# A change to a kernel

A Trainium2 kernel in raw Bass. Each change is traced through the code before it is run; then its result is given, and at the end why.

## The inputs

The reference program's inputs, by name, type and shape:

~~~text
x: float32 [16, 128, 1024]
ctx_4096: float32 [16, 128, 1024]
g_xattn: float32 [2]
g_ffn: float32 [2]
L0_xattn_Wq: float32 [1024, 1024]
L0_xattn_bq: float32 [1024]
L0_xattn_Wk: float32 [1024, 1024]
L0_xattn_bk: float32 [1024]
L0_xattn_Wv: float32 [1024, 1024]
L0_xattn_bv: float32 [1024]
L0_xattn_interference: float32 [16, 4, 4]
L0_xattn_amp: float32 [1]
L0_xattn_Wo: float32 [1024, 1024]
L0_xattn_bo: float32 [1024]
L0_ffn_W: float32 [1024, 1024]
L0_ffn_bias: float32 [1024]
L0_ffn_A: float32 [16, 16, 1024]
L0_ffn_Bf: float32 [16, 1024, 16]
L0_ffn_coeffs: float32 [16]
L0_ffn_scales: float32 [16]
L1_xattn_Wq: float32 [128, 128]
L1_xattn_bq: float32 [128]
L1_xattn_Wk: float32 [128, 128]
L1_xattn_bk: float32 [128]
L1_xattn_Wv: float32 [128, 128]
L1_xattn_bv: float32 [128]
L1_xattn_Wo: float32 [128, 128]
L1_xattn_bo: float32 [128]
L1_ffn_weight: float32 [1024, 1024]
L1_ffn_bias: float32 [1024]
L1_ffn_centroids: float32 [64, 1024]
L1_ffn_assignments: int32 [1024]
~~~

## The kernel

This version passes the check below. Parts that the changes do not touch are left out, as marked.

~~~python
from contextlib import ExitStack
import numpy as np
import concourse.bass as bass
from concourse import mybir
F32 = mybir.dt.float32
F32R = mybir.dt.float32r
BF16 = mybir.dt.bfloat16
I32 = mybir.dt.int32
ALU = mybir.AluOpType
ACT = mybir.ActivationFunctionType
X = mybir.AxisListType.X
P = 128
B = 16
D = 1024
NC = D // P
TOK = B * P
M = 4
HD = 16
HP = 32
UH = 8
NU = D // (UH * HD)
WIN, PADL = 16, 8
TSTEP = P - WIN + 1
NT1 = 9
# ... lines 25 to 31 stand in the diff
    return t + START + 1 - depth
def t_range(i):
    if i == 0:
# ... lines 35 to 40 stand in the diff
    def __init__(self, nc):
        super().__init__()
        self.nc, self.sems = nc, []
        self.callback(self.clear)
    def clear(self):
        self.nc.clear_and_free_semaphores(self.sems)
        self.nc.all_engine_barrier()
def scope(nc, ctx):
    def sb(name, shape, dt=F32):
        return ctx.enter_context(nc.sbuf_tensor(name, shape, dt))
    def ps(name, shape, dt=F32):
        return ctx.enter_context(nc.psum_tensor(name, shape, dt))
    def sem(name):
        ctx.sems.append(nc.alloc_semaphore(name=name))
        return ctx.sems[-1]
    return sb, ps, sem
def begin(eng, *sems):
    for s in sems:
        eng.sem_inc(s, START)
def one_ahead(eng, turns, first, second, started=False):
    if not started:
        first(0, 0)
    with eng.Fori(0, turns // 2 - 1) as i:
# ... lines 64 to 69 left out
def setup(nc, e):
    with Stage(nc) as ctx:
        sb, ps, sem = scope(nc, ctx)
        rep_mask = sb("rep_mask", [P, P])
        perm = sb("perm", [P, P])
        coef = sb("coef", [P, NC, M])
        amp = sb("amp", [P, 1])
        coefs = sb("coefs", [P, NC, M])
        tmp = sb("tmp", [P, NC, P])
# ... lines 79 to 87 stand in the diff
        def _(sp):
            for dst, src in ((e.ident[:], e.i["ident"]), (rep_mask[:], e.i["rep_mask"]), (perm[:], e.i["perm"]),
                             (coef[:], e.i["coef"]), (amp[:], rep(e.i["amp"])),
# ... lines 91 to 96 stand in the diff
            act.activation(e.gate[:], graw[:], ACT.Tanh).then_inc(gate, 1)
        @block.vector
        def _(dve):
            dve.wait_ge(ld, 160)
            dve.tensor_copy(bvr[:], bv[:].unsqueeze(2).to_broadcast([P, NC, P]))
            dve.tensor_scalar(coefs[:], coef[:], amp[:, 0:1], 0.1, ALU.mult, ALU.mult).then_inc(vec, 1)
            dve.wait_ge(vec, 1)
            axm = lambda a: a.rearrange("p (a x m) -> p a x m", a=2, m=2)
            for c in range(NC):
                co = coefs[:, c, :].rearrange("p (m a) -> p a m", a=2).unsqueeze(2).to_broadcast([P, 2, 32, 2])
                dve.tensor_tensor(axm(tmp[:, c, :]), axm(rep_mask[:]), co, ALU.mult).then_inc(vec, 1)
            for c in range(NC):
                dve.wait_ge(vec, 2 + c)
                dve.tensor_tensor(e.fold[:, c, :], tmp[:, c, :], perm[:], ALU.add).then_inc(folded, 1)
# ... lines 111 to 116 left out
            dve.wait_ge(gate, 1)
        @block.tensor
        def _(pe):
            for c in range(NC):
                pe.wait_ge(folded, c + 1)
                pe.matmul(pb[:, 0, 2 * c:2 * c + 2], e.fold[:, c, :], bqk[:, :, c], start=True, stop=True,
                          skip_group_check=True)
                m = pe.matmul(pv[:, c // 4, c % 4 * P:(c % 4 + 1) * P], bvr[:, c, :], e.fold[:, c, :],
                              start=True, stop=True, skip_group_check=True)
            m.then_inc(pe_done, 1)
class FoldedWeight:
    def __init__(self, nc, ctx, e, name, src, scale=1.0, share=None, raw=None):
        sb, ps, sem = scope(nc, ctx)
        self.e, self.src, self.scale = e, src, scale
# ... lines 131 to 138 left out
        self.loaded = [sem(f"{name}_loaded{k}") for k in range(RAW)]
# ... lines 140 to 142 left out
    def load(self, sp):
        w = self.src.rearrange("(o p) c -> o p c", p=P)
        with sp.Fori(0, NC // RAW) as i:
            for k in range(RAW):
                sp.wait_ge(self.folded, free(self.base + RAW * i + k, RAW))
# ... lines 148 to 160 left out
    def _views(self, i, k, h, banks):
        v = banks[:, 2 * (k % 2) + h, :].rearrange("p (c o) -> p c o", c=4)
        at = (slice(None), slice(4 * h, 4 * h + 4), bass.ts(RAW * i + k, P))
        return v, self.hi[at], self.lo[at]
    def split_hi(self, act, banks):
        if not self.base:
            begin(act, self.hi_done)
        with act.Fori(0, NC // RAW) as i:
            for k in range(RAW):
                act.wait_ge(self.folded, done(self.base + RAW * i + k))
                for h in range(2):
                    v, hi, _ = self._views(i, k, h, banks)
# ... lines 173 to 188 left out
        sb, ps, sem = scope(nc, ctx)
        self.src, self.lowrank, self.raw, self.a, self.bt = src, lowrank, raw, a, bt
# ... lines 191 to 198 left out
        self.summed = sem(f"{name}_summed")
    def load_lowrank(self, sp):
        a, bt, co, sc = self.lowrank
        for dst, src in ((self.ce[:, 0, :], co), (self.ce[:, 1, :], sc),
                         (self.bt, bt.rearrange("(k p) n -> p k n", p=P)),
                         (self.a, a.rearrange("(k p) n -> p k n", p=P))):
# ... lines 205 to 252 left out
        sb, ps, sem = scope(nc, ctx)
# ... lines 254 to 257 left out
        self.mark = sb(f"{name}_mark", [P, 1])
# ... lines 259 to 284 left out
class Norm:
    def __init__(self, nc, ctx, name):
        sb, ps, sem = scope(nc, ctx)
# ... lines 288 to 292 left out
        self.mark = sb(f"{name}_mark", [P, 1])
# ... lines 294 to 307 left out
    def run(self, dve, t, k, src, dst):
# ... lines 309 to 315 left out
        dve.tensor_scalar(self.veps[:, k:k + 1], self.mv[:, k, 1:2], 1e-5, None, ALU.add).then_inc(self.step, 1)
        dve.wait_ge(self.root, t + 2)
        return dve.tensor_scalar(dst, src, self.mv[:, k, 0:1], self.rstd[:, k:k + 1], ALU.subtract, ALU.mult)
def project_q(nc, e):
    G = B // 2
    with Stage(nc) as ctx:
        sb, ps, sem = scope(nc, ctx)
        w = FoldedWeight(nc, ctx, e, "wq", e.i["Wq0"], QS)
        ln = Norm(nc, ctx, "qln")
        xin = sb("q_xin", [P, 4, D]); xn = sb("q_xn", [P, 2, D])
        xt = [sb("q_xt_hi", [P, 2, NC, 2 * P], F32R), sb("q_xt_lo", [P, 2, NC, 2 * P], F32R)]
        out = [sb("q_out_hi", [P, 2, 2, NC, P], F32R), sb("q_out_lo", [P, 2, 2, NC, P], F32R)]
        tb = ps("q_tb", [P, 4, 512]); qb = ps("q_qb", [P, 4, 512])
        x_in = [sem(f"q_x_in{k}") for k in range(4)]
        normed = sem("q_normed"); turned = sem("q_turned"); xhi = sem("q_xhi"); xlo = sem("q_xlo")
        mm = sem("q_mm"); qhi = sem("q_qhi"); qlo = sem("q_qlo")
        q_out = [sem(f"q_q_out{s}") for s in range(2)]
        block = ctx.enter_context(nc.Block())
        by_batch = lambda a: a.rearrange("p (b t) -> p b t", b=2)
        @block.sync
        def _(sp):
            begin(sp, *q_out)
            def load(g, s, i):
                for k in range(2):
                    sp.wait_ge(normed, free(2 * g + k, 4))
                    sp.dma_start(xin[:, 2 * s + k, :], e.i["x"][2 * g + k]).then_inc(x_in[2 * s + k], 16)
            def store(g, s, i):
                sp.wait_ge(qlo, done(NC * g + NC - 1))
# ... lines 344 to 350 stand in the diff
            load(1, 1, 0)
            staggered(sp, G, 2, [(2, load), (0, store)], started=(load,))
            for k in range(2):
                sp.wait_ge(q_out[k], 64 * (G // 2) + START)
        @block.gpsimd
        def _(pool):
            ln.pool(pool, G)
        @block.vector
        def _(dve):
            begin(dve, normed, xlo, qlo)
            def normalise(g, s, i):
                for k in range(2):
                    dve.wait_ge(x_in[2 * s + k], 16 * i + 16)
                    dve.wait_ge(turned, free(2 * g + k))
                    ln.run(dve, 2 * g + k, k, xin[:, 2 * s + k, :], xn[:, k, :]).then_inc(normed, 1)
            def turned_lo(g, s, i):
                for k in range(2):
                    dve.wait_ge(xhi, done(2 * g + k))
                    for h in range(2):
                        at = (slice(None), s, slice(4 * h, 4 * h + 4), slice(k * P, (k + 1) * P))
                        a = dve.tensor_tensor(xt[1][at], tb[:, 2 * k + h, :].rearrange("p (c t) -> p c t", c=4),
                                              xt[0][at].bitcast(F32), ALU.subtract)
                    a.then_inc(xlo, 1)
            def outputs(g, s, first):
                for o in range(first, first + NC // 2):
                    dve.wait_ge(qhi, done(NC * g + o))
                    dve.scalar_tensor_tensor(out[1][:, s, :, o, :], by_batch(qb[:, o % 4, 0:2 * P]),
                                             e.bqf[:, o:o + 1], out[0][:, s, :, o, :].bitcast(F32),
                                             ALU.add, ALU.subtract).then_inc(qlo, 1)
# ... lines 380 to 382 left out
        def _(act):
            begin(act, xhi, qhi)
            def turned_hi(g, s, i):
                for k in range(2):
                    act.wait_ge(turned, done(2 * g + k))
# ... lines 388 to 390 left out
                    a.then_inc(xhi, 1)
            def outputs(g, s, i, first):
                if first == 0:
                    act.wait_ge(q_out[s], 64 * i + START)
                for o in range(first, first + NC // 2):
                    act.wait_ge(mm, done(NC * g + o))
# ... lines 397 to 401 left out
        def _(pe):
            begin(pe, turned, mm)
            def weights():
                w.fold(pe, qb)
                w.ready(pe)
            def turn(g, s, i):
                for k in range(2):
                    pe.wait_ge(normed, done(2 * g + k))
                    pe.wait_ge(xlo, free(2 * g + k))
                    for c in range(NC):
                        m = pe.transpose(tb[:, 2 * k + c // 4, c % 4 * P:(c % 4 + 1) * P],
                                         xn[:, k, c * P:(c + 1) * P], e.ident[:])
                    m.then_inc(turned, 1)
            def product(g, s, first):
                pe.wait_ge(xlo, done(2 * g + 1))
                for o in range(first, first + NC // 2):
                    pe.wait_ge(qlo, free(NC * g + o, 4))
                    three_passes(pe, qb[:, o % 4, 0:2 * P],
                                 lambda x, c: (w.hi, w.lo)[x][:, c, o * P:(o + 1) * P],
                                 lambda y, c: xt[y][:, s, c, :], range(NC)).then_inc(mm, 1)
            staggered(pe, G, 2, [(0, lambda g, s, i: product(g, s, 0)), (1, turn),
                                 (0, lambda g, s, i: product(g, s, NC // 2))], between=weights)
def project_kv(nc, e):
    G = B // 2
    with Stage(nc) as ctx:
        sb, ps, sem = scope(nc, ctx)
# ... lines 428 to 433 left out
        k_lo = sb("kv_k_lo", [P, 2, NC, P], F32R)
        k_hi = raw[:, 2:4, :].rearrange("p b (o t) -> p b o t", o=NC).bitcast(F32R)
        kb = ps("kv_kb", [P, 4, 512]); vb = ps("kv_vb", [P, 4, 512])
        c_in = sem("kv_c_in"); chi = sem("kv_chi"); clo = sem("kv_clo"); mm = sem("kv_mm")
        khi = sem("kv_khi"); klo = sem("kv_klo"); vmm = sem("kv_vmm"); vdone = sem("kv_vdone")
        k_out = sem("kv_k_out"); v_out = [sem(f"kv_v_out{s}") for s in range(2)]
        block = ctx.enter_context(nc.Block())
        ctx_t = e.i["ctxT"].rearrange("(c p) t -> p c t", p=P)
        by_batch = lambda a: a.rearrange("p (b t) -> p b t", b=2)
        @block.sync
        def _(sp):
            begin(sp, k_out, *v_out)
            def load(g, s, i):
                sp.wait_ge(clo, free(g, 1))
                sp.dma_start(cin[:], ctx_t[:, :, bass.ts(g, 2 * P)]).then_inc(c_in, 16)
# ... lines 449 to 458 stand in the diff
                    sp.dma_start(e.v0[2 * g + k], vout[:, k, :]).then_inc(v_out[k], 16)
            load(0, 0, 0)
            wk.load(sp)
# ... lines 462 to 468 stand in the diff
        def _(dve):
            begin(dve, clo, klo, vdone)
            def inputs(g, s):
                dve.wait_ge(chi, done(g))
                dve.tensor_tensor(ct[1][:, s], cin[:], ct[0][:, s].bitcast(F32), ALU.subtract).then_inc(clo, 1)
            def outputs(g, s):
                for o in range(NC):
                    dve.wait_ge(khi, done(NC * g + o))
                    dve.scalar_tensor_tensor(k_lo[:, :, o, :], by_batch(kb[:, o % 4, 0:2 * P]), e.bkf[:, o:o + 1],
                                             k_hi[:, :, o, :].bitcast(F32), ALU.add, ALU.subtract).then_inc(klo, 1)
                for k in range(2):
                    dve.wait_ge(v_out[k], 16 * g + START)
                    for h in range(2):
                        dve.wait_ge(vmm, done(4 * g + 2 * k + h))
                        dve.tensor_tensor(vout[:, k, h * 512:(h + 1) * 512], vb[:, 2 * k + h, :],
                                          e.bvf[:, h * 512:(h + 1) * 512], ALU.add).then_inc(vdone, 1)
# ... lines 485 to 487 left out
            one_ahead(dve, G, inputs, outputs, started=True)
        @block.scalar
        def _(act):
            begin(act, chi, khi)
            def inputs(g, s):
                act.wait_ge(c_in, 16 * g + 16)
# ... lines 494 to 500 stand in the diff
                                   bias=e.bkf[:, o:o + 1]).then_inc(khi, 1)
            inputs(0, 0)
            wk.split_hi(act, kb)
            wv.split_hi(act, kb)
            one_ahead(act, G, inputs, outputs, started=True)
        @block.tensor
        def _(pe):
            begin(pe, mm, vmm)
# ... lines 509 to 511 left out
            def product(g, s):
                pe.wait_ge(clo, done(g))
                for o in range(NC):
                    pe.wait_ge(klo, free(NC * g + o, 4))
                    three_passes(pe, kb[:, o % 4, 0:2 * P],
                                 lambda x, c: (wk.hi, wk.lo)[x][:, c, o * P:(o + 1) * P],
                                 lambda y, c: ct[y][:, s, c, :], range(NC)).then_inc(mm, 1)
                for k in range(2):
                    for h in range(2):
                        pe.wait_ge(vdone, free(4 * g + 2 * k + h, 4))
                        three_passes(pe, vb[:, 2 * k + h, :],
                                     lambda x, c: ct[x][:, s, c, k * P:(k + 1) * P],
                                     lambda y, c: (wv.hi, wv.lo)[y][:, c, h * 512:(h + 1) * 512],
                                     range(NC)).then_inc(vmm, 1)
# ... lines 526 to 532 stand in the diff
        for lead, f in stages:
            place = s + lead
            if place < 0 or (last and place >= per_loop) or (s < 0 and f in started):
                continue
            turn = i + 1 if place >= per_loop else i
            f(per_loop * turn + place % per_loop, place % per_loop, turn)
# ... lines 539 to 544 stand in the diff
    turns = units // per_loop
    with eng.Fori(0, turns - 1) as i:
        for s in range(per_loop):
            step(i, s, False)
    for s in range(per_loop):
        step(turns - 1, s, True)
class Units:
    def __init__(self, layer):
        self.layer = layer
        self.per_batch = NU if layer == 0 else NT1
        self.per_loop = 2 * self.per_batch
# ... lines 556 to 561 left out
def attend(nc, e, layer, w=None):
    un = Units(layer)
    n = f"a{layer}_"
    with Stage(nc) as ctx:
        sb, ps, sem = scope(nc, ctx)
        if layer == 0:
            pairs, length = 16, P
        else:
            pairs, length = 4, D
        qs = sb(n + "qs", [P, 2, pairs, length], F32R)
        ks = sb(n + "ks", [P, 2, pairs, length], F32R)
        heads = 64 if layer == 0 else UH * NT1
        vraw = sb(n + "vraw", [P, 2, heads, HD])
        vpad = sb(n + "vpad", [P, 2, heads, HP])
        nmax = sb(n + "nmax", [P, 2, UH])
        probs = sb(n + "probs", [P, 2, UH, P])
        pt = sb(n + "pt", [P, 2, UH * P])
        osb = sb(n + "osb", [P, 2, 2 * P])
        rinv = sb(n + "rinv", [P, 2, UH])
        att = sb(n + "att", [P, 2, un.per_batch * P])
        stores = 1 if layer == 0 else 5
        mark = sb(n + "mark", [P, 1])
# ... lines 584 to 592 left out
        s_bank = ps(n + "s_bank", [P, 4, 512]); t_bank = ps(n + "t_bank", [P, 2, 512])
        o_bank = ps(n + "o_bank", [P, 1, 512]); b_bank = ps(n + "b_bank", [P, 1, 512])
        v_zeroed = sem(n + "v_zeroed"); const = sem(n + "const")
        qk_in = [sem(n + f"qk_in{k}") for k in range(2)]
        v_in = [sem(n + f"v_in{k}") for k in range(2)]
        v_ready = sem(n + "v_ready")
        scored = sem(n + "scored"); maxed = sem(n + "maxed"); expd = sem(n + "expd")
        turned = sem(n + "turned"); ev_dve = sem(n + "ev_dve"); ev_act = sem(n + "ev_act")
        valued = sem(n + "valued"); ev_o = sem(n + "ev_o"); back = sem(n + "back")
        inv = sem(n + "inv"); padmax = sem(n + "padmax"); normed = sem(n + "normed")
        out_sem = [sem(n + f"out{k}") for k in range(2)]
        block = ctx.enter_context(nc.Block())
        upb = un.per_batch
        def twice(a):
            return a.rearrange("r p x -> (r p) x").unsqueeze(1).to_broadcast([64, 2, a.shape[2]])
# ... lines 608 to 612 left out
        def _(sp):
# ... lines 614 to 617 left out
            def load_half(u, s, i):
                if s % 4:
                    return
                h, b = s // 4 % 2, 2 * i + s // NU
                sp.wait_ge(scored, done(u - 5))
                part = slice(h * pairs * P, (h + 1) * pairs * P)
                sp.dma_start(qs[:, h].rearrange("p s t -> p (s t)").bitcast(F32),
                             twice(e.q0[b][:, :, part])).then_inc(qk_in[h], 16)
                sp.dma_start(ks[:, h].rearrange("p s t -> p (s t)").bitcast(F32),
                             e.k0[b][:, :, part].rearrange("r j x -> (r j) x")).then_inc(qk_in[h], 16)
# ... lines 628 to 635 left out
            def load_values(u, s, i):
                if s % upb:
                    return
                slot, b = s // upb, 2 * i + s // upb
                sp.wait_ge(v_ready, free(b))
                flat = vraw[:, slot].rearrange("p h d -> p (h d)")
                if layer == 0:
                    sp.dma_start(flat, e.v0[b]).then_inc(v_in[slot], 16)
                else:
                    rows = e.v1[b]
                    windows = bass.AP(rows.tensor, rows.offset, [[P, P], [TSTEP * P, NT1 - 1], [1, P]])
                    sp.dma_start(flat[:, 0:(NT1 - 1) * P], windows).then_inc(v_in[slot], 16)
                    sp.dma_start(flat[:, (NT1 - 1) * P:], rows[D - P:D, :]).then_inc(v_in[slot], 16)
# ... lines 649 to 722 left out
            def value_out(u, s, i):
                m, k = un.rows(s), s % 2
                dve.wait_ge(valued, done(u))
                dve.wait_ge(back, free(u))
                dve.tensor_copy(osb[:, k, :].rearrange("p (g t) -> p g t", g=2)[:, :, 0:m],
                                o_bank[:, 0, 0:2 * P].rearrange("p (g t) -> p g t", g=2)[:, :, 0:m]).then_inc(ev_o, 1)
# ... lines 729 to 753 left out
            def exponential(u, s, i):
                m, k = un.rows(s), s % 2
                act.wait_ge(maxed, done(u))
                act.wait_ge(turned, free(u))
                if un.edge(s) is not None:
                    act.activation(epad[0:m, un.edge(s), :], low[0:m, un.edge(s), :], ACT.Exp)
                for h in range(UH):
                    a = act.activation(probs[0:m, k, h, :], scores(s)[0:m, h, :], ACT.Exp,
                                       bias=nmax[0:m, k, h:h + 1])
                a.then_inc(expd, 1)
# ... lines 764 to 805 left out
            def turn(u, s, i):
                m, k = un.rows(s), s % 2
                pe.wait_ge(expd, done(u))
                pe.wait_ge(ev_dve, free(u, 1))
                pe.wait_ge(ev_act, free(u, 1))
                for h in range(UH):
                    a = pe.transpose(t_bank[:, h // 4, h % 4 * P:h % 4 * P + m], probs[0:m, k, h, :],
                                     e.ident[0:m, 0:m])
                a.then_inc(turned, 1)
# ... lines 815 to 829 left out
            def turn_back(u, s, i):
                m, k = un.rows(s), s % 2
                pe.wait_ge(ev_o, done(u))
                pe.wait_ge(normed, free(u, 1))
                for g in range(2):
                    a = pe.transpose(b_bank[0:m, 0, g * P:(g + 1) * P], osb[:, k, g * P:g * P + m], e.ident[:])
                a.then_inc(back, 1)
            staggered(pe, B * upb, un.per_loop, [(4, score), (2, turn), (1, value), (0, turn_back)])
def gemm(nc, e, name, w, src, resid, gate, bias, dst, mask=None):
# ... lines 839 to 841 left out
        sb, ps, sem = scope(nc, ctx)
        if ln_on:
            ln = Norm(nc, ctx, n + "ln")
        xin = sb(n + "xin", [P, 4, D])
        rows = sb(n + "rows", [P, 4, D])
        xt = [sb(n + "xt_hi", [P, 2, NC, P], F32R), sb(n + "xt_lo", [P, 2, NC, P], F32R)]
# ... lines 848 to 850 left out
        bias_in = sem(n + "bias_in"); masked = sem(n + "masked")
        x_in = [sem(n + f"x_in{k}") for k in range(4)]
        ready = sem(n + "ready") if ln_on else None
        turned = sem(n + "turned"); xhi = sem(n + "xhi"); xlo = sem(n + "xlo"); mm = sem(n + "mm")
        based = sem(n + "based"); gated = sem(n + "gated"); summed = sem(n + "res_added")
        out_sem = [sem(n + f"out{k}") for k in range(2)]
        block = ctx.enter_context(nc.Block())
# ... lines 858 to 868 left out
            def store(t, s, i):
                sp.wait_ge(summed, done(t))
                sp.dma_start(dst[t], out[:, s % 2, :]).then_inc(out_sem[s % 2], 16)
# ... lines 872 to 880 left out
            def _(pool):
                ln.pool(pool, B // 2)
# ... lines 883 to 923 left out
        def _(act):
            begin(act, xhi)
            def turned_hi(t, s, i):
                k = s % 2
                act.wait_ge(turned, done(t))
                act.wait_ge(mm, free(t))
                act.activation(xt[0][:, k].rearrange("p (a c) t -> p a (c t)", a=2),
                               tb[:, 2 * k:2 * k + 2, :], ACT.Copy).then_inc(xhi, 1)
            staggered(act, B, 4, [(0, turned_hi)])
# ... lines 933 to 935 left out
            def turn(t, s, i):
                if ln_on:
                    pe.wait_ge(ready, done(t))
                else:
                    pe.wait_ge(x_in[s], 16 * loads * (i + 1))
                pe.wait_ge(xlo, free(t))
                for c in range(NC):
                    m = pe.transpose(tb[:, 2 * (s % 2) + c // 4, c % 4 * P:(c % 4 + 1) * P],
                                     rows[:, s % 2 if ln_on else s, c * P:(c + 1) * P], e.ident[:])
                m.then_inc(turned, 1)
# ... lines 946 to 959 left out
        sb, ps, sem = scope(nc, ctx)
# ... lines 961 to 966 left out
        xin = sb("f0_xin", [P, 4, D]); rows = sb("f0_rows", [P, 2, D])
        xt = [sb("f0_xt_hi", [P, 2, NC, P], F32R), sb("f0_xt_lo", [P, 2, NC, P], F32R)]
# ... lines 969 to 972 left out
        tb, gb, pb, vb = banks[:, 0:2, :], banks[:, 2:4, :], banks[:, 4:6, :], banks[:, 6:8, :]
        w_in = sem("p1_w_in"); scaled = sem("p1_scaled"); bias_in = sem("f0_bias_in")
        x_in = [sem(f"f0_x_in{k}") for k in range(4)]; c_in = [sem(f"p1_c_in{k}") for k in range(2)]
        ready = sem("f0_ready"); turned = sem("f0_turned"); xhi = sem("f0_xhi"); xlo = sem("f0_xlo")
        mm = sem("f0_mm"); based = sem("f0_based"); summed = sem("f0_res_added")
        normed = sem("p1_normed"); pmm = [sem("p1_qmm"), sem("p1_kmm")]; hi = [sem("p1_qhi"), sem("p1_khi")]
# ... lines 979 to 981 left out
        block = ctx.enter_context(nc.Block())
        halves = lambda a: a.rearrange("p (a b) -> p a b", a=2)
        gate = e.gate[:, 2:3]
# ... lines 985 to 988 left out
            def load_x(t, s, i):
                sp.wait_ge(summed, free(2 * t + 1, 8))
                sp.dma_start(xin[:, s, :], e.x1[t]).then_inc(x_in[s], 16)
# ... lines 992 to 998 left out
                def store(t, s, i):
                    sp.wait_ge(lo[j], done(t))
                    for c in range(2 + 2 * j):
                        sp.dma_start(dram[t][:, c, :],
                                     qk[j][c % 2][:, s % 2, :].bitcast(F32)).then_inc(qk_out[j][s % 2], 16)
# ... lines 1004 to 1027 left out
        def _(pool):
            ln1.start(pool)
            ln2.start(pool)
            staggered(pool, B, 4, [(3, lambda t, s, i: ln1.pool_tile(pool, t, s % 2)),
                                   (1, lambda t, s, i: ln2.pool_tile(pool, t, s % 2))])
# ... lines 1033 to 1050 left out
            def output(h):
                def run(t, s, i):
                    k, part = s % 2, slice(h * 512, h * 512 + 512)
                    dve.wait_ge(mm, done(2 * t + h))
                    dve.wait_ge(based, t + 1)
                    dve.wait_ge(x_out[k], 16 * (2 * i + s // 2) + START)
                    dve.scalar_tensor_tensor(x2[:, k, part], gb[:, h, :], gate, xin[:, s, part],
                                             ALU.mult, ALU.add).then_inc(summed, 1)
                return run
# ... lines 1060 to 1110 left out
            def turn(t, s, i):
                pe.wait_ge(ready, done(t))
                pe.wait_ge(xlo, free(t, 1))
                for c in range(NC):
                    m = pe.transpose(tb[:, c // 4, c % 4 * P:(c % 4 + 1) * P],
                                     rows[:, s % 2, c * P:(c + 1) * P], e.ident[:])
                m.then_inc(turned, 1)
            def product(h):
                def run(t, s, i):
                    if h == 0:
                        pe.wait_ge(xlo, done(t))
                    pe.wait_ge(summed, free(2 * t + h))
                    three_passes(pe, gb[:, h, :], lambda x, c: xt[x][:, s % 2, c, :],
                                 lambda y, c: (w.hi, w.lo)[y][:, c, h * 512:(h + 1) * 512],
                                 range(NC)).then_inc(mm, 1)
                return run
# ... lines 1127 to 1151 left out
def select(nc, e, w):
    with Stage(nc) as ctx:
        sb, ps, sem = scope(nc, ctx)
# ... lines 1155 to 1166 left out
        w_in = sem("se_w_in"); prep = sem("se_prep")
        a_in_sem = [sem(f"se_a_in{k}") for k in range(4)]; x2_in = [sem(f"se_x2_in{k}") for k in range(4)]
        a_turned = sem("se_a_turned"); a_out = sem("se_a_out"); o_mm = sem("se_o_mm"); o_out = sem("se_o_out")
        summed = sem("se_summed"); normed = sem("se_normed"); x_turned = sem("se_x_turned")
        x_out = sem("se_x_out"); logit = sem("se_logit"); lowed = sem("se_lowed"); expd = sem("se_expd")
        small = sem("se_small"); lows = sem("se_lows"); chosen = sem("se_chosen"); fin = sem("se_fin"); fin_pe = sem("se_fin_pe")
        out_sem = [sem(f"se_out{k}") for k in range(2)]
        block = ctx.enter_context(nc.Block())
# ... lines 1175 to 1190 left out
            def store(t, s, place, i):
                sp.wait_ge(summed, done(t))
                sp.dma_start(e.x3[t], x3[:, s, :]).then_inc(out_sem[s], 16)
# ... lines 1194 to 1197 left out
        def _(pool):
            ln.start(pool)
            w.start(pool)
            with pool.Fori(0, B // 2) as i:
                w.load(pool, i)
                for k in range(2):
                    ln.pool_tile(pool, 2 * i + k, k)
                    (w.split_lo if k else w.split_hi)(pool, i)
# ... lines 1206 to 1249 left out
        def _(act):
            begin(act, a_out, o_out, x_out, expd)
            act.wait_ge(prep, 2)
            def attention_out(t, s, place, i):
                act.wait_ge(a_turned, done(t))
                act.wait_ge(o_mm, free(t))
                act.activation(halves(att_t[:, s, :]), ab[:], ACT.Copy).then_inc(a_out, 1)
            def projected(t, s, place, i):
                act.wait_ge(o_mm, done(t))
                act.wait_ge(summed, free(t))
                act.activation(halves(delta[:, s, :]), ob[:], ACT.Identity, bias=gbo[:],
                               scale=e.gate[:, 1:2]).then_inc(o_out, 1)
            def rows_out(t, s, place, i):
                act.wait_ge(x_turned, done(t))
                act.wait_ge(logit, free(t))
                act.activation(xt[:, s].rearrange("p (a c) t -> p a (c t)", a=2), xb[:], ACT.Copy).then_inc(x_out, 1)
            def exponential(t, s, place, i):
                act.wait_ge(lowed, done(t))
                act.activation(ex[:, s, :], lb[:, 0, 0:NCL], ACT.Exp, bias=low[:, s, 1:2],
                               scale=10.0).then_inc(expd, 1)
            batches(act, [(3, projected), (4, attention_out), (2, rows_out), (1, exponential)])
        @block.tensor
        def _(pe):
# ... lines 1273 to 1286 left out
            def turn_rows(t, s, place, i):
                pe.wait_ge(normed, done(t))
                pe.wait_ge(x_out, free(t, 1))
                for c in range(NC):
                    m = pe.transpose(xb[:, c // 4, c % 4 * P:(c % 4 + 1) * P], xn[:, s, c * P:(c + 1) * P],
                                     e.ident[:])
                m.then_inc(x_turned, 1)
            def logits(t, s, place, i):
                pe.wait_ge(x_out, done(t))
                pe.wait_ge(expd, free(t, 1))
                for c in range(NC):
                    m = pe.matmul(lb[:, 0, 0:NCL], xt[:, s, c, :], cent[:, c, :], start=(c == 0), stop=(c == NC - 1))
                m.then_inc(logit, 1)
            batches(pe, [(3, project), (4, turn_attention), (2, turn_rows), (1, logits)])
            pe.wait_ge(chosen, done(B - 1))
            pe.matmul(cb[0:NCL, 0, 0:1], seen[:], ones[:], start=True, stop=True).then_inc(fin_pe, 1)
            pe.wait_ge(fin, 1)
            for h in range(2):
# ... lines 1305 to 1314 stand in the diff
        e.row_mask = scope(nc, ctx)[0]("row_mask", [P, D])
        select(nc, e, w)
        gemm(nc, e, "f1", w, None, e.x3, lambda t: e.token_gate[:, bass.ds(t, 1)], e.i["bf1"], e.out,
             mask=e.row_mask[:])
def program(nc, ins, out, stages=99):
    e = Env()
    e.i = ins
    dram = lambda name, shape, dt=F32: nc.dram_tensor(name, shape, dt).ap()
    e.q0 = dram("q0", [B, 32, 2, 32 * P]); e.k0 = dram("k0", [B, 32, 4, 32 * P])
    e.v0 = dram("v0", [B, P, D])
    e.att0 = dram("att0", [B, P, D])
    e.x1 = dram("x1", [B, P, D]); e.x2 = dram("x2", [B, P, D]); e.x3 = dram("x3", [B, P, D])
    e.q1 = dram("q1", [B, 32, 2, 4 * D]); e.k1 = dram("k1", [B, 32, 4, 4 * D])
    e.v1 = dram("v1", [B, D, P]); e.att1 = dram("att1", [B, D, P])
    with ExitStack() as ctx:
        sb, ps, sem = scope(nc, ctx)
        e.ident = sb("ident_sb", [P, P]); e.fold = sb("fold", [P, NC, P])
        e.gate = sb("gate", [P, 4])
# ... lines 1333 to 1338 left out
def layout(x, ctx_4096, g_xattn, g_ffn, L0_xattn_Wq, L0_xattn_bq, L0_xattn_Wk, L0_xattn_bk, L0_xattn_Wv, L0_xattn_bv,
# ... lines 1340 to 1343 left out
    part, free_ = np.arange(P)[:, None], np.arange(P)[None, :]
# ... lines 1345 to 1399 left out
~~~

## The check

Each version is built for the chip and then run in the instruction-level simulator with its race detector on. The run must end, and the outputs must be finite and agree with the reference within bounds. A version can fail by a data race, a semaphore race, a deadlock, NaN or inf, wrong values, a read of memory that it has not written, or a refusal by the build. The simulator fills memory that was never written with NaN and refuses most reads of bytes that still belong to an earlier tile. The race detector takes semaphore waits and drains, with what follows from them, as order. Queue order serves between TensorE's matmuls and transposes, except in the row-tile case below; on another engine it does not order a compute instruction's write after an earlier compute instruction's read, whatever the distance. It also counts as data races, when nothing orders them, two engines on one PSUM bank and 32-partition quadrant, reads included; two matmuls from different row tiles of one tiling mode into one bank and quadrant; and two Pool instructions in which different Q7 cores both read or both write the same 16 partitions, the cores being counted from each operand's start partition. A wait on an engine's compute instruction covers its earlier compute instructions. Most reads of SBUF or PSUM bytes last written under another tensor's name are refused, padding included.

## Change 1, to the kernel above

~~~diff
--- before.py
+++ after.py
@@ -25,7 +25,7 @@
 NCL = 64
 QS = 0.25
 RAW = 4
-START = 16
+START = 32
 def done(t):
     return t + START + 1
 def free(t, depth=2):
@@ -35,6 +35,7 @@
         return 0, PADL + TSTEP, 0
     t0 = PADL + TSTEP * i
     return t0, min(TSTEP, D - t0), min(t0 - PADL, D - P)
+K_ROWS = ((0, slice(1, 16)), (0, slice(17, 32)), (1, slice(0, 32)), (2, slice(0, 32)), (3, slice(0, 32)))
 class Env:
     pass
 class Stage(ExitStack):
@@ -79,9 +80,11 @@
         bqk = sb("bqk", [P, 2, NC]); bv = sb("bv", [P, NC])
         bvr = sb("bvr", [P, NC, P])
         graw = sb("graw", [P, 4])
+        unit = sb("unit", [P, D])
         pb = ps("pb", [P, 2, 512])
         pv = ps("pv", [P, 2, 512])
         ld = sem("su_ld"); vec = sem("su_vec"); pe_done = sem("su_pe"); gate = sem("su_gate"); folded = sem("su_folded")
+        unit_set = sem("su_unit_set"); unit_out = sem("su_unit_out")
         block = ctx.enter_context(nc.Block())
         rep = lambda a: a.partition_broadcast(P)
         @block.sync
@@ -91,6 +94,12 @@
                              (bqk[:, 0, :], e.i["bq0"]), (bqk[:, 1, :], e.i["bk0"]), (bv[:], e.i["bv0"]),
                              (graw[:, 0:2], rep(e.i["g_xattn"])), (graw[:, 2:4], rep(e.i["g_ffn"]))):
                 sp.dma_start(dst, src).then_inc(ld, 16)
+            sp.wait_ge(unit_set, 1)
+            sp.dma_start(e.k0[:, 0:32:16, 0, :], unit[:]).then_inc(unit_out, 16)
+            sp.wait_ge(unit_out, 16)
+        @block.gpsimd
+        def _(pool):
+            pool.memset(unit[:], 1.0).then_inc(unit_set, 1)
         @block.scalar
         def _(act):
             act.wait_ge(ld, 160)
@@ -344,7 +353,7 @@
                 for b in range(2):
                     for part in range(2):
                         sp.dma_start(e.q0[2 * g + b][:, part, :],
-                                     out[part][:, s, b].rearrange("p o t -> p (o t)").bitcast(F32)
+                                     out[1 - part][:, s, b].rearrange("p o t -> p (o t)").bitcast(F32)
                                      ).then_inc(q_out[s], 16)
             load(0, 0, 0)
             w.load(sp)
@@ -449,10 +458,9 @@
             def store_k(g, s, i):
                 sp.wait_ge(klo, done(NC * g + NC - 1))
                 for b in range(2):
-                    for j in range(4):
-                        sp.dma_start(e.k0[2 * g + b][:, j, :],
-                                     (k_hi, k_lo)[j % 2][:, b].rearrange("p o t -> p (o t)").bitcast(F32)
-                                     ).then_inc(k_out, 16)
+                    for j, r in K_ROWS:
+                        src = (k_lo, k_hi)[j % 2][4 * r.start:4 * r.stop, b].rearrange("p o t -> p (o t)")
+                        sp.dma_start(e.k0[2 * g + b][r, j, :], src.bitcast(F32)).then_inc(k_out, 16)
             def store_v(g, s, i):
                 for k in range(2):
                     sp.wait_ge(vdone, 2 * (2 * g + k) + 2 + START)
@@ -462,7 +470,7 @@
             wv.load(sp)
             load(1, 1, 0)
             staggered(sp, G, 2, [(2, load), (0, store_k), (0, store_v)], started=(load,))
-            sp.wait_ge(k_out, 128 * G + START)
+            sp.wait_ge(k_out, 160 * G + START)
             for k in range(2):
                 sp.wait_ge(v_out[k], 16 * G + START)
         @block.vector
@@ -494,7 +502,7 @@
                 act.wait_ge(vmm, 4 * g - 4 + START)
                 act.activation(ct[0][:, s], cin[:], ACT.Copy).then_inc(chi, 1)
             def outputs(g, s):
-                act.wait_ge(k_out, 128 * g + START)
+                act.wait_ge(k_out, 160 * g + START)
                 for o in range(NC):
                     act.wait_ge(mm, done(NC * g + o))
                     act.activation(k_hi[:, :, o, :], by_batch(kb[:, o % 4, 0:2 * P]), ACT.Identity,
@@ -526,7 +534,7 @@
             with pe.Fori(0, G // 2) as i:
                 for s in range(2):
                     product(2 * i + s, s)
-def staggered(eng, units, per_loop, stages, between=None, at=0, started=()):
+def staggered(eng, units, per_loop, stages, between=None, at=0, started=(), opening=None):
     top = max(lead for lead, _ in stages)
     assert top <= per_loop
     def step(i, s, last):
@@ -539,6 +547,8 @@
     for s in range(-top, 0):
         if between and s == at:
             between()
+        if opening:
+            opening(s)
         step(0, s, False)
     if between and at == 0:
         between()
@@ -1305,10 +1315,242 @@
                 m = pe.matmul(ob[:, h, :], sel[:], onehot[:, h * 512:(h + 1) * 512], start=True, stop=True)
             m.then_inc(fin_pe, 1)
 def attention0(nc, e):
+    G, L = 4, 7
+    N = B * NU
+    pairs = 16
     with Stage(nc) as ctx:
-        w = EarlyWeight(nc, ctx, "wo", e.i["WoT0"])
-        attend(nc, e, 0, w)
-        gemm(nc, e, "wo", w, e.att0, e.i["x"], lambda t: e.gate[:, 0:1], e.i["bo0"], e.x1)
+        sb, ps, sem = scope(nc, ctx)
+        w = [sb("wo_hi", [P, NC, D], F32R), sb("wo_lo", [P, NC, D], F32R)]
+        qs = sb("a0_qs", [P, 4, pairs, P], F32R)
+        ks = sb("a0_ks", [P, 4, pairs, P], F32R)
+        vraw = sb("a0_vraw", [P, D])
+        vpad = sb("a0_vpad", [P, 2, 64, HP])
+        nmax = sb("a0_nmax", [P, 2, UH * G])
+        nrow = sb("a0_nrow", [UH * G, 2, P], F32R)
+        pt = sb("a0_pt", [P, 2, UH, P])
+        osb = sb("a0_osb", [P, 2, 2, P])
+        rinv = sb("a0_rinv", [P, 2, UH])
+        att = sb("a0_att", [P, 2, P])
+        xt = [sb("wo_xt_hi", [P, 2, P], F32R), sb("wo_xt_lo", [P, 2, P], F32R)]
+        xin = sb("wo_xin", [P, 2, D])
+        gbias = sb("wo_gbias", [P, D])
+        wraw = sb("wo_raw", [P, RAW, D])
+        mark = sb("a0_mark", [P, 1])
+        s_bank = ps("a0_s_bank", [P, 2, 512]); st_bank = ps("a0_st_bank", [P, 2, 512])
+        o_bank = ps("a0_o_bank", [P, 1, 512]); b_bank = ps("a0_b_bank", [P, 1, 512])
+        gb = ps("wo_gb", [P, 2, 512])
+        zeroed = sem("a0_zeroed"); bias_in = sem("wo_bias_in"); scaled = sem("wo_scaled")
+        w_in = [sem(f"wo_w_in{k}") for k in range(RAW)]; whi = sem("wo_whi"); wlo = sem("wo_wlo")
+        qk_in = [sem(f"a0_qk_in{k}") for k in range(4)]
+        v_in = sem("a0_v_in"); v_ready = sem("a0_v_ready")
+        scored = sem("a0_scored"); maxed = sem("a0_maxed"); turned = sem("a0_turned"); rowed = sem("a0_rowed")
+        shift_in = [sem(f"a0_shift_in{k}") for k in range(2)]
+        st_done = sem("a0_st_done"); expd = sem("a0_expd"); valued = sem("a0_valued"); ev_o = sem("a0_ev_o")
+        back = sem("a0_back"); inv = sem("a0_inv"); normed = sem("a0_normed")
+        tposed = sem("wo_tposed"); xhi = sem("wo_xhi"); xlo = sem("wo_xlo"); mm = sem("wo_mm")
+        x_in = [sem(f"wo_x_in{k}") for k in range(2)]; based = sem("wo_based"); summed = sem("wo_summed")
+        out_sem = [sem(f"wo_out{k}") for k in range(2)]
+        block = ctx.enter_context(nc.Block())
+        b_cols = slice(0, 2 * P); n_cols = slice(2 * P, 3 * P); t_cols = slice(3 * P, 4 * P)
+        def twice(a):
+            return a.rearrange("r p x -> (r p) x").unsqueeze(1).to_broadcast([64, 2, a.shape[2]])
+        def group_last(s):
+            return s % G == G - 1
+        @block.sync
+        def _(sp):
+            begin(sp, *out_sem)
+            sp.dma_start(gbias[:], e.i["bo0"].partition_broadcast(P)).then_inc(bias_in, 16)
+            def load_half(u, s, i):
+                if s % G:
+                    return
+                slot, b = s // G, 2 * i + s // NU
+                sp.wait_ge(st_done, done(u - 13))
+                part = slice(slot % 2 * pairs * P, (slot % 2 + 1) * pairs * P)
+                sp.dma_start(qs[:, slot].rearrange("p s t -> p (s t)").bitcast(F32),
+                             twice(e.q0[b][:, :, part])).then_inc(qk_in[slot], 16)
+                sp.dma_start(ks[:, slot].rearrange("p s t -> p (s t)").bitcast(F32),
+                             e.k0[b][:, :, part].rearrange("r j x -> (r j) x")).then_inc(qk_in[slot], 16)
+            def load_values(u, s, i):
+                if s % NU == 0:
+                    b = 2 * i + s // NU
+                    sp.wait_ge(v_ready, free(b, 1))
+                    sp.dma_start(vraw[:], e.v0[b]).then_inc(v_in, 16)
+            def load_x(u, s, i):
+                if s % NU == 0:
+                    k = s // NU
+                    sp.wait_ge(out_sem[k], 16 * i + START)
+                    sp.dma_start(xin[:, k, :], e.i["x"][2 * i + k]).then_inc(x_in[k], 16)
+            def store(u, s, i):
+                if s % NU == NU - 1:
+                    k = s // NU
+                    sp.wait_ge(summed, done(2 * (2 * i + k) + 1))
+                    sp.dma_start(e.x1[2 * i + k], xin[:, k, :]).then_inc(out_sem[k], 16)
+            def load_weights(s):
+                r = s + NC
+                if r >= 0:
+                    if r >= RAW:
+                        sp.wait_ge(wlo, r - RAW + 1)
+                    sp.dma_start(wraw[:, r % RAW, :], e.i["WoT0"][r * P:(r + 1) * P, :]).then_inc(w_in[r % RAW], 16)
+            staggered(sp, N, 16, [(0, store), (16, load_half), (14, load_values), (6, load_x)], opening=load_weights)
+            for k in range(2):
+                sp.wait_ge(out_sem[k], 16 * (B // 2) + START)
+        @block.gpsimd
+        def _(pool):
+            pool.memset(mark[:], 0.0)
+            pool.memset(vpad[:], 0.0).then_inc(zeroed, 1)
+            pool.wait_ge(zeroed, 1)
+            pool.memset(vpad[:, :, :, HD:HD + 1], 1.0).then_inc(zeroed, 1)
+            pool.wait_ge(zeroed, 2)
+            begin(pool, v_ready)
+            pool.wait_ge(scaled, 1)
+            with pool.Fori(0, B // 2) as i:
+                for k in range(2):
+                    b = 2 * i + k
+                    pool.wait_ge(v_in, 16 * (b + 1))
+                    pool.wait_ge(valued, NU * (b - 1) + START)
+                    pool.wait_ge(v_ready, free(b, 1))
+                    pool.tensor_tensor(mark[:], mark[:], mark[:], ALU.mult)
+                    pool.tensor_copy(vpad[:, k, :, 0:HD].rearrange("p (m x) d -> p m x d", m=4),
+                                     vraw[:].rearrange("p (x d m) -> p m x d", d=HD, m=4)).then_inc(v_ready, 1)
+                    pool.wait_ge(x_in[k], 16 * (i + 1))
+                    pool.tensor_tensor(xin[:, k, :], xin[:, k, :], gbias[:], ALU.add).then_inc(based, 1)
+        @block.vector
+        def _(dve):
+            begin(dve, maxed, normed, xlo, summed)
+            dve.wait_ge(bias_in, 16)
+            dve.tensor_scalar(gbias[:], gbias[:], e.gate[:, 0:1], None, ALU.mult).then_inc(scaled, 1)
+            def maximum(u, s, i):
+                dve.wait_ge(scored, done(u))
+                to = nmax[:, s // G % 2, :].rearrange("p (a x) -> p a x", a=2)[:, :, 4 * (s % G):4 * (s % G) + 4]
+                dve.tensor_reduce(to, s_bank[:].rearrange("p b (h x) -> p b h x", h=4), X, ALU.max,
+                                  negate=True).then_inc(maxed, 1)
+            def rows_lo(u, s, i):
+                dve.wait_ge(xhi, done(u))
+                dve.tensor_tensor(xt[1][:, s % 2, :], b_bank[:, 0, t_cols], xt[0][:, s % 2, :].bitcast(F32),
+                                  ALU.subtract).then_inc(xlo, 1)
+            def divide(u, s, i):
+                k = s % 2
+                dve.wait_ge(back, done(u))
+                o = b_bank[:, 0, b_cols].rearrange("p (h d) -> p h d", d=HP)
+                dve.reciprocal(rinv[:, k, :], o[:, :, HD]).then_inc(inv, 1)
+                dve.wait_ge(inv, u + 1)
+                dve.tensor_tensor(att[:, k, :].rearrange("p (h d) -> p h d", d=HD), o[:, :, 0:HD],
+                                  rinv[:, k, :].unsqueeze(2).to_broadcast([P, UH, HD]), ALU.mult).then_inc(normed, 1)
+            def output(u, s, i):
+                if s % NU != NU - 1:
+                    return
+                k = s // NU
+                dve.wait_ge(mm, done(u))
+                dve.wait_ge(based, 2 * i + k + 1)
+                for h in range(2):
+                    part = slice(h * 512, h * 512 + 512)
+                    dve.scalar_tensor_tensor(xin[:, k, part], gb[:, h, :], e.gate[:, 0:1], xin[:, k, part],
+                                             ALU.mult, ALU.add).then_inc(summed, 1)
+            def weights_lo(s):
+                r = s + NC
+                if r >= 0:
+                    dve.wait_ge(whi, r + 1)
+                    dve.tensor_tensor(w[1][:, r, :], wraw[:, r % RAW, :], w[0][:, r, :].bitcast(F32),
+                                      ALU.subtract).then_inc(wlo, 1)
+            staggered(dve, N, 16, [(L + 3, maximum), (1, rows_lo), (2, divide), (0, output)], opening=weights_lo)
+        @block.scalar
+        def _(act):
+            begin(act, expd, ev_o, xhi)
+            def shift(u, s, i):
+                if not group_last(s):
+                    return
+                g, k = 4 * i + s // G, s // G % 2
+                nth = 2 * i + s // G // 2
+                act.wait_ge(turned, g + 1)
+                act.wait_ge(shift_in[k], 16 * nth)
+                act.activation(nrow[:, k, :], b_bank[0:UH * G, 0, n_cols], ACT.Copy).then_inc(rowed, 1)
+                act.wait_ge(rowed, g + 1)
+                act.dma_start(qs[0:65:64, s // G, :, :].bitcast(F32), nrow[:, k, :].bitcast(F32)).then_inc(shift_in[k], 16)
+            def exponential(u, s, i):
+                act.wait_ge(st_done, done(u))
+                act.wait_ge(valued, free(u))
+                act.activation(pt[:, s % 2], st_bank[:].rearrange("p b (h x) -> p (b h) x", h=4), ACT.Exp).then_inc(expd, 1)
+            def rows_hi(u, s, i):
+                act.wait_ge(tposed, u + 1)
+                act.wait_ge(mm, free(u))
+                act.activation(xt[0][:, s % 2, :], b_bank[:, 0, t_cols], ACT.Copy).then_inc(xhi, 1)
+            def value_out(u, s, i):
+                act.wait_ge(valued, done(u))
+                act.wait_ge(back, free(u))
+                act.activation(osb[:, s % 2], o_bank[:, 0, 0:2 * P].rearrange("p (g t) -> p g t", g=2),
+                               ACT.Copy).then_inc(ev_o, 1)
+            def weights_hi(s):
+                r = s + NC
+                if r >= 0:
+                    act.wait_ge(w_in[r % RAW], 16 * (r // RAW + 1))
+                    act.activation(w[0][:, r, :], wraw[:, r % RAW, :], ACT.Copy).then_inc(whi, 1)
+            staggered(act, N, 16, [(L + 2, shift), (4, exponential), (1, rows_hi), (3, value_out)], opening=weights_hi)
+        @block.tensor
+        def _(pe):
+            begin(pe, scored, st_done, valued, back, mm)
+            pe.wait_ge(zeroed, 2)
+            def turn_max(u, s, i):
+                if group_last(s):
+                    pe.wait_ge(maxed, done(u))
+                    pe.wait_ge(normed, done(u - L - 1))
+                    pe.transpose(b_bank[0:UH * G, 0, n_cols], nmax[:, s // G % 2, :], e.ident[:]).then_inc(turned, 1)
+            def score(u, s, i):
+                slot = s // G
+                if s % G == 0:
+                    pe.wait_ge(qk_in[slot], 32 * (i + 1))
+                pe.wait_ge(maxed, free(u, 1))
+                for j in range(4):
+                    for half in range(2):
+                        at = slice(64 * half, 64 * half + 64)
+                        a = pe.matmul(s_bank[:, half, j * P:(j + 1) * P], qs[at, slot, 4 * (s % G) + j, :],
+                                      ks[at, slot, 4 * (s % G) + j, :], start=True, stop=True, skip_group_check=True)
+                a.then_inc(scored, 1)
+            def score_t(u, s, i):
+                slot = s // G
+                if s % G == 0:
+                    pe.wait_ge(shift_in[slot % 2], 16 * (2 * i + slot // 2 + 1))
+                pe.wait_ge(expd, free(u, 1))
+                for j in range(4):
+                    for half in range(2):
+                        at = slice(64 * half, 64 * half + 64)
+                        a = pe.matmul(st_bank[:, half, j * P:(j + 1) * P], ks[at, slot, 4 * (s % G) + j, :],
+                                      qs[at, slot, 4 * (s % G) + j, :], start=True, stop=True, skip_group_check=True)
+                a.then_inc(st_done, 1)
+            def value(u, s, i):
+                if s % NU == 0:
+                    pe.wait_ge(v_ready, done(2 * i + s // NU))
+                pe.wait_ge(expd, done(u))
+                pe.wait_ge(ev_o, free(u, 1))
+                for half in range(2):
+                    for j in range(4):
+                        a = pe.matmul(o_bank[32 * j:32 * j + 32, 0, half * P:half * P + P],
+                                      vpad[:, s // NU, UH * (s % NU) + 2 * j + half, :], pt[:, s % 2, 4 * half + j, :],
+                                      start=True, stop=True, skip_group_check=True)
+                a.then_inc(valued, 1)
+            def turn(u, s, i):
+                pe.wait_ge(normed, done(u))
+                turned_with = s + L + 1
+                ended = isinstance(i, int) and 16 * i + turned_with >= N
+                if group_last(turned_with) and not ended:
+                    pe.wait_ge(rowed, 4 * i + turned_with // G + 1)
+                pe.transpose(b_bank[:, 0, t_cols], att[:, s % 2, :], e.ident[:]).then_inc(tposed, 1)
+            def turn_back(u, s, i):
+                pe.wait_ge(ev_o, done(u))
+                for g in range(2):
+                    a = pe.transpose(b_bank[:, 0, g * P:(g + 1) * P], osb[:, s % 2, g, :], e.ident[:])
+                a.then_inc(back, 1)
+            def product(u, s, i):
+                c, k = s % NU, s % 2
+                pe.wait_ge(xlo, done(u))
+                for y, x in ((0, 0), (1, 0), (0, 1)):
+                    for h in range(2):
+                        if c == 0 and x == y == 0:
+                            pe.wait_ge(summed, done(2 * (2 * i + s // NU) - 2 + h))
+                        m = pe.matmul(gb[:, h, :], xt[x][:, k, :], w[y][:, c, h * 512:(h + 1) * 512],
+                                      start=c == 0 and x == y == 0, stop=c == NU - 1 and x == 1)
+                m.then_inc(mm, 1)
+            staggered(pe, N, 16, [(L + 2, turn_max), (L + 3, score), (4, score_t), (3, value), (1, turn),
+                                  (2, turn_back), (0, product)], between=lambda: pe.wait_ge(wlo, NC))
 def select_ffn1(nc, e):
     with Stage(nc) as ctx:
         w = EarlyWeight(nc, ctx, "f1", e.i["WfT1"])
~~~

### Trace

1. Hunks, in the diff's order.
- `START` goes from 16 to 32: every `done`, `free` and `begin`.
- `K_ROWS`: five (j, rows) pieces that skip rows 0 and 16 of j=0.
- `unit` [128,1024], semaphores `unit_set`, `unit_out`.
- Pool memsets `unit` to 1; SP stores it to `e.k0[:, 0:32:16, 0, :]`.
- The `q0` store swaps parts: part 0 is lo, part 1 is hi.
- `store_k`: `K_ROWS` pieces, even j from `k_lo`, odd j from `k_hi`.
- Two `k_out` waits go from 128 to 160 per group.
- `staggered` gains `opening(s)` in the prologue.
- `attention0` is rewritten as one stage: PSUM `s_bank` 2, `st_bank` 2, `o_bank` 1, `b_bank` 1, `gb` 2. `b_bank` is cut into `b_cols`, `n_cols`, `t_cols`.

2. Setup. `unit` holds 128×1024 = 131072 elements, the destination 16×2×4096 = 131072. The DMA waits `unit_set` ≥ 1, and SP waits `unit_out` ≥ 16 before the stage barrier. `K_ROWS` covers rows 1–15 and 17–31 of j=0 and all rows of j=1..3, so every row of `k0` has exactly one writer.

3. `k_out`: 2 batches × 5 DMAs × 16 = 160 per group; the final wait is 160×8+32 = 1312. The constants agree with the DMA count. Whether omitted lines hold a literal 16 for `START` cannot be seen.

4. Split product. The `ks` partition is 4r+j; the `qs` partition is 2(2r+part)+copy. Partitions 0..3 pair q_lo·k_lo, q_lo·k_hi, q_hi·k_lo, q_hi·k_hi. Partitions 0 and 64 carry ones in `ks` in place of a lo·lo term. `nmax` column 16a+4(s%4)+j becomes `nrow` row 16a+pair, which lands in `qs` partition 64a at that pair. The shift therefore meets the ones, and the mapping is consistent.

5. Space. PSUM: 2+2+1+1+2 = 8 banks, exactly full. SBUF in KiB: `w` 64, `qs` 32, `ks` 32, `vraw` 4, `vpad` 16, `nrow` 1, `pt` 8, `osb` 2, `att` 1, `xt` 2, `xin` 8, `gbias` 4, `wraw` 16, in all 190 and under 1 of small tiles. `ident` and `fold` add 4.5 and `gate` 16 bytes; the other persistent tensors are in omitted lines. The visible total is about 195 of roughly 208.

6. Operands. Pool touches SBUF only. Each DVE instruction has at most one PSUM tensor input. `score` and `score_t` send row tile 0–63 to bank 0 and row tile 64–127 to bank 1, so different row tiles never share a bank. The `shift` DMA steps partitions in dim 0 only, 2×2048 elements from 32×128; the Trainium skill does not say whether a step of 64 partitions is accepted there.

7. Schedule at step t (prologue t < 0).
- PE: `turn_max`(t+9), `score`(t+10), `score_t`(t+4), `value`(t+3), `turn`(t+1), `turn_back`(t+2), `product`(t).
- ACT: `shift`(t+9), `exponential`(t+4), `rows_hi`(t+1), `value_out`(t+3).
- DVE: `maximum`(t+10), `rows_lo`(t+1), `divide`(t+2), `output`(t).

8. Can the prologue deadlock? `load_half` for u=0,4,8,12 waits `st_done` ≥ 20, 24, 28, 32, all met by `begin`. `load_weights` at s=−4 waits `wlo` ≥ 1, given by DVE at s=−8 after `maximum`(0) and (1), whose inputs were issued at s=−16. `load_values` for b=1 (s=−6) waits `v_ready` ≥ 33, which Pool gives before it waits on `x_in[0]`. `score_t`(0) at t=−4 waits `shift_in[0]` ≥ 16 from `shift`(3) at t=−6. No cycle appears.

9. SBUF reuse.
- `qs`/`ks` slot of u was last read by `score_t`(u−13); `st_done` `done(u - 13)` closes it.
- The shift DMA overwrites `qs` rows that `score` read: `rowed` follows `turned`, `maxed`, `scored`.
- `vpad[:, k]` for b=2 waits `valued` ≥ 8+32, that is units 0..7 finished.
- `att` and `rinv` slot of u: `back` `done(u)` follows `turn`(u−1), which waited `normed`(u−1).
- `xt` slot: `act.wait_ge(mm, free(u))`, and `rows_lo` follows `xhi`.
- `gb` half h: `summed` `done(2b-2+h)` before the `start` matmul.
Each has its wait.

10. `b_bank` is one bank used by three engines. The Trainium skill, "PSUM — Partial Sum Buffer", states that two engines on one bank and quadrant collide even at disjoint columns. Every pair of accesses needs an order.

11. `turn_max`(t+9) waits `normed` `done(u - L - 1)` = `divide`(t+1). That follows `rows_lo`(t) on DVE, which waited `xhi`(t). All earlier readers are covered.

12. `turn`(t+1) waits `normed`(t+1), and `rowed` when `turned_with` ends a group. For s=3, i=0: `turned_with` = 11, wait `rowed` ≥ 3, the increment of `shift`(11), g=2. For i=7, s=11 and 15 give 131 and 135 ≥ 128, and the wait is dropped where no shift exists. The counts match.

13. Is `turn_back` kept from `shift` at t=−2? PE runs `turn_max`(7), which raises `turned` to 2. ACT's `shift`(7) then reads `b_bank[0:32, 0, n_cols]`. `turn`(−1) is skipped because `place < 0`, and its `rowed` wait is skipped with it. `turn_back`(0) writes `b_bank[:, 0, 0:256]` after only `ev_o` `done(0)`, raised at ACT step −3, before `shift`(7). The other PE waits of that step are `maxed`, `expd`(1), `expd`(0) and `ev_o`(0); `expd`(1) comes from ACT step −3. Before that read `shift`(7) waits only `turned` and `shift_in[1]` ≥ 0. Neither side waits for the other, and both touch quadrant 0 of the bank.

14. Is `turn_back`(t+2) kept from `rows_hi`(t+1)? At t=−1, `turn`(0) raises `tposed` to 1. `rows_hi`(0) waits `act.wait_ge(tposed, u + 1)` and `mm` ≥ 31, then reads `t_cols` on all 128 partitions. PE goes on to `turn_back`(1), whose one wait is `pe.wait_ge(ev_o, done(u))`, from `value_out`(1) at ACT step −2. A wait on `turn`(0) covers earlier PE instructions, not the later `turn_back`(1). ACT's only wait on `back` sits in `value_out`, after `rows_hi`. At t=50 the pair is `rows_hi`(51) and `turn_back`(52); the last is `rows_hi`(126) and `turn_back`(127). A PE write and an ACT read of one bank are unordered on every step.

15. `rows_lo`(t+1) waits only `xhi`, so its read of `t_cols` is also unordered against `turn_back`(t+2). `divide`(t+2) waits `back` and follows the `xhi` wait, which orders it in the steady state.

16. Remaining semaphores. `qk_in[slot]` is waited at 32(i+1), both DMAs in full. `shift_in[k]` has one DMA in flight through `16 * nth`. `w_in` has one semaphore per slot, reloaded after `wlo`. `out_sem` ends at 16×8+32 = 160. None can be met by a partial count.

17. Weighing. The printed lines show no build refusal, and the earlier stages' counts stay consistent. The missing orders on `b_bank` exist on every schedule. The first is at t=−2, `turn_back`(0) against `shift`(7); from t=−1 on, `turn_back` against `rows_hi` and `rows_lo` recurs each step. These come before any output is compared. The forecast is a data race, a PSUM bank conflict on `a0_b_bank`.

Verdict before the run: it fails with a data race (chance of passing: 5 in 100).

### Result

The version failed with a data race.

~~~text
PsumBankConflict: PSUM bank conflict (core 0): PE WRITE(a0_b_bank) and the earlier Activation READ(a0_b_bank) both use PSUM bank 5, partitions 0-31, and nothing orders them: the earlier instruction is Activation instruction #230 and engine PE is only synchronized with Activation instructions through #228.
Prior Instruction I-4702 : ACT Activation wait:S[a0_shift_in1]>=0 out=[dt.float32r@a0_nrow_set+128:[[256, 32], [1, 128]]] in=[dt.float32@a0_b_bank_set+256:[[512, 32], [1, 128]], 0, 1, 0] func=ActivationFunctionType.Copy  update:S[a0_rowed]++1
Current Instruction I-5277 :  PE Matmult wait:S[a0_ev_o]>=33 out=[dt.float32@a0_b_bank_set:[[512, 128], [1, 128]]] in=[dt.float32@ident_sb_set:[[128, 128], [1, 128]], dt.float32@a0_osb_set:[[512, 128], [1, 128]]] start_tensor_calc=True stop_tensor_calc=True is_transpose=True tile_size=(128, 128) tile_position=(0, 0) 
~~~

## Trying a fix

Step 13 found it: the message's PE write is `turn_back(0)`, waiting `a0_ev_o` >= 33; its Activation read #230 is `shift(7)`, while PE knows Activation only through #228. Steps 14 and 15 name the same slip against `rows_hi` and `rows_lo`. `turn_back` must wait for both.

~~~diff
--- before.py
+++ after.py
@@ -1537,4 +1537,6 @@
             def turn_back(u, s, i):
                 pe.wait_ge(ev_o, done(u))
+                pe.wait_ge(rowed, 2)
+                pe.wait_ge(xlo, free(u, 1))
                 for g in range(2):
                     a = pe.transpose(b_bank[:, 0, g * P:(g + 1) * P], osb[:, s % 2, g, :], e.ident[:])
~~~

`rowed` >= 2 holds `turn_back(0)` until `shift(7)` has read; later it is already met. `free(u, 1)` on `xlo` means `rows_lo(u-1)`, which follows `rows_hi(u-1)` and the `shift` before it. `turn(u-1)` precedes on PE, and nothing these waits need comes from a later PE instruction, so no cycle appears. A fault hidden behind the first, or wrong values from the new layout, remains the main risk. Chance of passing: 77 in 100.

The patched version passed the check.

The run confirms that the two added waits together close the reported pair and the `rows_hi` and `rows_lo` pairs; it tested neither wait alone, and the patched version was not run on a chip. The patch cures the fault and keeps the whole change. It gives up the overlap of `turn_back` with `rows_hi` and `rows_lo` of the unit before. A `rowed` wait behind the transpose in `turn_max` could replace the constant 2.

## Why change 1 failed

The Trainium skill, "PSUM — Partial Sum Buffer", decides it: two engines on one bank and quadrant need an order, disjoint columns included. Before the change, the printed `turn_back` waited `normed` `free(u, 1)`. The rewrite moves that wait into `turn(u-1)`, just before `turn_back(u)`, and puts the transposed maxima and the transposed `att` into `b_bank` as well. No wait then orders `turn_back(0)` after `shift(7)`, or `turn_back(u)` after `rows_hi(u-1)` and `rows_lo(u-1)`. A chip is exposed too: if the two accesses overlap, that page reports `PSUM_COLLISION` and wrong reads.

The trace in hindsight. Step 13 decided it, naming the reported pair and the skipped `rowed` wait; step 17 ranked it first.

Step 13 has one false detail: "`maxed`, `expd`(1), `expd`(0) and `ev_o`(0)". `value`(1) waits `expd` `done(1)` = 34, as `score_t`(2) does, so no `expd`(0) wait occurs. The list also omits `normed` ≥ 32 and `qk_in[2]` ≥ 32. None of these orders the pair.

The second fault of steps 14 and 15 follows from the code but was not run alone; the patched version closes it with the `xlo` wait.

Steps 3 and 5 rested on left-out lines. The patched version's pass shows that no left-out literal for `START` breaks the check, that the space fits, and that the build accepts step 6's 64-partition DMA; on a chip that DMA is not run.

To carry over. When several stages of a staggered pipeline share one PSUM bank, run the prologue steps by hand, because a stage skipped there takes its waits with it. At each step, check that any two accesses from different engines to the same quadrant of the bank are ordered by waits or drains and what follows from them, reads against reads and disjoint columns included.
